# A change to a kernel

A Trainium2 kernel in raw Bass. Each change is traced through the code before it is run; then its result is given, and at the end why.

## The inputs

From the reference program:

~~~python
kernel_name = 'mk_adj_ffn_d2_adj_r2_99be3e'
~~~

The reference program's inputs, by name, type and shape:

~~~text
x: float32 [32, 256, 128]
adj: float32 [256, 256]
L0_gnn_bias_in: float32 [256, 128]
L0_gnn_bias_out: float32 [256, 128]
L0_gnn_gate_w_in: float32 [128, 1]
L0_gnn_gate_b_in: float32 [256, 1]
L0_gnn_gate_w_out: float32 [128, 1]
L0_gnn_gate_b_out: float32 [256, 1]
L0_gnn_loop_gate: float32 [128, 1]
L0_ffn_W1: float32 [128, 512]
L0_ffn_b1: float32 [512]
L0_ffn_Wg: float32 [512, 8]
L0_ffn_bg: float32 [8]
L0_ffn_Wd: float32 [8, 512, 128]
L0_ffn_bd: float32 [8, 128]
L1_gnn_Wg0: float32 [128, 128]
L1_gnn_bg0: float32 [128]
L1_gnn_Wg1: float32 [128, 128]
L1_gnn_bg1: float32 [128]
L1_gnn_Wih: float32 [4, 512, 128]
L1_gnn_Whh: float32 [4, 512, 128]
L1_gnn_bih: float32 [4, 512]
L1_gnn_bhh: float32 [4, 512]
L1_ffn_router_w: float32 [8, 128]
L1_ffn_w1: float32 [8, 341, 128]
L1_ffn_w2: float32 [8, 128, 341]
L1_ffn_w3: float32 [8, 341, 128]
~~~

## The kernel

This version passes the check below. Parts that the changes do not touch are left out, as marked.

~~~python
from contextlib import ExitStack, contextmanager
import concourse.bass as bass
from concourse import mybir
P = 128
F32 = mybir.dt.float32
I32 = mybir.dt.int32
U32 = mybir.dt.uint32
ALU = mybir.AluOpType
ACT = mybir.ActivationFunctionType
AX_X = mybir.AxisListType.X
PE_ENGINE = mybir.EngineType.PE
DVE_ENGINE = mybir.EngineType.DVE
# ... lines 13 to 26 left out
class RouteSems(HiddenSems):
    def __init__(self, xn, tr, xt, h, act, lg, st, flat, ranks, ranks_sb, mask, tiles, dest):
        super().__init__(tr, xt, h, act, lg)
        self.xn, self.st = xn, st
        self.flat, self.ranks, self.ranks_sb, self.mask, self.tiles, self.dest = flat, ranks, ranks_sb, mask, tiles, dest
# ... lines 32 to 35 left out
def build(nc, x, adj_t, bias_io, gate_w, gate_b, w1, b1, wg, bg, wd, bd, g0_w, g0_b, g1_w, g1_b, wih_t, whh_t, bih, bhh,
          router_t, up_t, down_t, out):
    TOK, D = x.shape
    NTILE = TOK // P
# ... lines 40 to 51 left out
    NH = NTILE // HALVES
# ... lines 53 to 58 left out
    READY = ((2 * NH - E + 1) // 8, (3 * NH - 2 * (E - 1)) // 8)
    GROUPS = list(range(READY[1])) + [CLOSED1 // 8] + list(range(READY[1], CLOSED1 // 8))
    def slot_of(i):
        return 8 * GROUPS[i // 8] + i % 8
    with ExitStack() as ctx:
# ... lines 64 to 73 left out
        X = sb("X", [P, NTILE, D])
# ... lines 75 to 79 left out
        xn = [sb(f"xn{u}", [P, 8, D]) for u in range(2)]
# ... lines 81 to 83 left out
        before = sb("before", [P, P])
# ... lines 85 to 116 left out
        MEAN = sb("MEAN", [P, NTILE])
        RSTD = sb("RSTD", [P, NTILE])
# ... lines 119 to 131 left out
        bank = [ctx.enter_context(nc.psum_tensor(f"bank{i}", [P, BANK], F32)) for i in range(8)]
# ... lines 133 to 179 left out
        def batch_of(g, batches):
            return [g < end for first, end in batches].index(True)
# ... lines 182 to 185 left out
        zt = [xn[u][:, :, :].rearrange("p t d -> p (t d)") for u in range(2)]
# ... lines 187 to 198 left out
        def route_sems(tag, hidden):
            return RouteSems(*(None if n in ("hidden", "gelu") and not hidden else sem(f"{tag}_{n}") for n in (
                "normed", "transposed", "copied", "hidden", "gelu", "logits", "staged",
                "softmax", "ranks", "ranks_copied", "mask", "tiles", "places")))
        rb, rd = route_sems("b1", True), route_sems("d1", False)
# ... lines 204 to 226 left out
        for half in range(HALVES):
# ... lines 228 to 242 left out
        b2_tr, b2_xt, b2_h, b2_act, b2_y, b2_yo = (sem("b2_" + n) for n in "tr xt h act y yo".split())
        r2 = HiddenSems(b2_tr, b2_xt, b2_h, b2_act, b2_y)
        b2_out = [sem("b2_out0"), sem("b2_out1")]
        NB2 = NSLOT0 // 4
# ... lines 247 to 250 left out
        c1_xn, c1_ax, c1_axc, c1_h, c1_hb, c1_hr, c1_z, c1_zc, c1_g, c1_f = (
# ... lines 252 to 257 left out
        zs = [view(R2, WK + (6 + u) * BANK, 4, P) for u in range(2)]
        l_x, l_g, l_act, l_ig, l_fc, l_c, l_tc, l_h = (sem("l_" + n) for n in "x g act ig fc c tc h".split())
        gb = [[view(R2, WK + (u * GATES + k) * BANK, BANK) for k in range(GATES)] for u in range(2)]
        cst = [view(R3, u * BANK, BANK) for u in range(2)]
        tcs = [view(R3, (2 + u) * BANK, BANK) for u in range(2)]
        hst = [view(R3, (4 + u) * BANK, BANK) for u in range(2)]
        t_tr, t_x, t_ln, t_rstd = (sem("t_" + n) for n in "transposed added stats rstd".split())
        r_cols = [[b[:, u * BANK:(u + 1) * BANK] for u in range(2)]
                  for b in (xt[1], xn[1][:, :, :].rearrange("p t d -> p (t d)"))]
        T_AT = {1: 1, 2: 2, 4: 3, 6: 4, 7: 5, 8: 6, 10: 7}
        XN_ACT_AT = {9: 0, 11: 2, 17: 4, 19: 5, 21: 6, 23: 7}
        XN_DVE_AT = {9: 1, 11: 3}
        R_AT = {12: 0, 13: 1, 14: 2, 15: 3, 22: 4, 24: 5, 25: 6, 26: 7}
# ... lines 271 to 279 stand in the diff
        d2_up_in = [sem(f"d2_up_in{j}") for j in range(8)]
        d2_meta, d2_meta_step = sem("d2_meta"), sem("d2_meta_step")
        RING = 7
        d2_out = [sem(f"d2_out{i}") for i in range(RING)]
        sl = [view(R3, u * KU * P, KU * P) for u in range(2)]
        hm = [view(R3, (2 + u) * KU * P, KU * P) for u in range(2)]
        lstm_w = [w[:, :, :].rearrange("p s n -> p (s n)") for w in (wih_sb, whh_sb)]
        wst = [BIG[:, j * 2 * UP:(j + 1) * 2 * UP] for j in range(4)]
        wst += [lstm_w[j // 2][:, (j % 2) * 2 * UP:(j % 2 + 1) * 2 * UP] for j in range(4)]
        xe = [view(XS, u * 8 * DR, 8, DR) for u in range(2)]
# ... lines 290 to 296 stand in the diff
        out_sem = sem("out_sem")
        GH = NH // MC
        Fb = [f.rearrange("p n b -> p b n") for f in F]
        lstm_steps = []
        for p, parts in ((1, 8), (2, 4), (3, 4), (4, 2)):
            nw = N // p
            edges = [nw * i // parts for i in range(parts + 1)]
            for i in range(0, parts, 2):
                for t in range(p):
                    for s in range(2):
                        lstm_steps.append((p, t, s, edges[i + s], edges[i + s + 1] - edges[i + s]))
        NL = len(lstm_steps)
# ... lines 309 to 315 left out
        gates_before, sums_before = [0], [0]
        for step in lstm_steps:
            gates_before.append(gates_before[-1] + len(gates_of(step[1])))
# ... lines 319 to 347 left out
        def wait_from(eng, semaphore, value):
            if not (isinstance(value, int) and value == 0):
# ... lines 350 to 357 left out
        def known_below(g, n):
            return isinstance(g, int) and g < n
        NGH = NG // HALVES
# ... lines 361 to 363 left out
        def _(sp):
            for g in range(NX):
                sp.dma_start(X[:, 8 * g:8 * g + 8, :],
                             x.rearrange("(t p) d -> p t d", p=P)[:, 8 * g:8 * g + 8, :]).then_inc(x_in[g], 16)
                if g == 0:
                    for dst, src in loads_a:
                        sp.dma_start(dst, src).then_inc(wa_in, 16)
            for dst, src in loads_b:
                sp.dma_start(dst, src).then_inc(wb_in, 16)
            for dst, src in loads_w:
                sp.dma_start(dst, src).then_inc(w_in, 16)
            sp.wait_ge(zero_ready, 1)
            sp.wait_ge(w_in, W_ALL)
            for rows in (sorted_in, expert_in):
                zv = rows.rearrange("(p n) d -> p (n d)", p=P)
                n = zv.shape[1]
                for i in range(0, n, ZW):
                    sp.dma_start(zv[:, i:min(i + ZW, n)], zero[:, 0:min(ZW, n - i)]).then_inc(zeroed, 16)
            def rows_of(rows, g, n):
                return rows[bass.ds(g * (n * P), n * P), :].rearrange("(t p) d -> p t d", p=P)
            def b2_store(g, k, u):
                sp.wait_ge(b2_yo, g + 1)
                sp.dma_start(rows_of(sorted_out, g, 4), yb[u]).then_inc(b2_out[u], 16)
            def b2_load(g, u):
                if not known_below(g, 2):
                    sp.wait_ge(b2_tr, g - 1)
                sp.dma_start(xs[u][:, 0:4, :], rows_of(sorted_in, g, 4)).then_inc(b2_in[u], 16)
# ... lines 391 to 393 left out
            sp.wait_ge(s_scat[0][0], 16 * NH)
            sp.wait_ge(a_t1, NA)
            b2_load(0, 0)
            b2_load(1, 1)
            run_pairs(sp, 2, B2A, b2_both)
            sp.wait_ge(s_scat[0][1], 16 * NH)
            run_pairs(sp, B2A, NB2, b2_both)
            for g in range(NB2 - 2, NB2):
                b2_store(g, g // 2, g % 2)
            sp.wait_ge(b2_y, NB2)
            sp.wait_ge(b2_yo, NB2)
            dv = down_sb.rearrange("p (e k d) -> p e k d", k=KU, d=D)
            for k in range(KU):
                sp.dma_start(dv[0:HC, :, k, :],
                             down_t[:, k * HC:(k + 1) * HC, :].rearrange("e p d -> p e d")).then_inc(up_in, 16)
            def d2_load(g):
                u = g % 2
                if g >= 2:
                    sp.wait_ge(d2_tr, 2 * (g - 1))
                    sp.wait_ge(d2_meta, g - 1)
                sp.dma_start(xe[u], rows_of(expert_in, GROUPS[g], 8)).then_inc(d2_in[u], 16)
            def d2_weights(g, first=0, end=8):
                at = slot_of(8 * g)
                _, er = nc.values_load_multi_w_load_instructions(
                    tile_e[0:1, at + first:at + end], engines=[SP_ENGINE], min_val=0, max_val=E - 1,
                    skip_runtime_bounds_check_because="clamped to the last expert where it is computed")
                for j in range(first, end):
                    if g > 0:
                        sp.wait_ge(d2_h, 8 * g - 7 + j)
                    elif j == 4:
# ... lines 424 to 441 stand in the diff
                                 X[:, t0:t0 + n, :]).then_inc(out_sem, 16)
            sp.wait_ge(rd.tiles, 1)
            d2_weights(0, 0, 4)
            sp.wait_ge(s_scat[1][0], 32 * NH)
            d2_load(0)
            d2_weights(0, 4, 8)
            d2_load(1)
            for g in range(1, ND2):
                if g + 1 < ND2 and g + 1 not in READY:
                    d2_load(g + 1)
                if g == READY[0]:
                    sp.wait_ge(rd.tiles, 2)
                elif g == READY[1]:
                    sp.wait_ge(rd.tiles, 3)
                d2_weights(g)
# ... lines 457 to 468 stand in the diff
            def step(ins):
                ins.then_inc(pool_step, 1)
                n_pool[0] += 1
                pool.wait_ge(pool_step, n_pool[0])
            pool.memset(zero, 0.0).then_inc(zero_ready, 1)
            step(pool.memset(ident[:, :], 0.0))
            step(pool.affine_select(out=ident[:, :], in_=ident[:, :], compare_op=ALU.not_equal, fill=1.0, base=0,
                                    pattern=[[-1, P]], channel_multiplier=1))
            pool.memset(wg_sb[:, :, E:QUAD], 0.0)
            pool.memset(gw_sb[:, 3:QUAD], 0.0)
            pool.memset(ones_row[:, :], 1.0)
            step(pool.memset(ones[:, :], 1.0))
# ... lines 481 to 489 left out
            def ln_finish(lo, hi, negated, done):
# ... lines 491 to 494 left out
                pool.tensor_tensor(d, me, mo, ALU.subtract)
                step(pool.tensor_tensor(v, ve, vo, ALU.add))
                pool.tensor_scalar(MEAN[:, lo:hi], s, 0.5, None, ALU.mult)
# ... lines 498 to 503 left out
                for i in range(3):
# ... lines 505 to 507 left out
                    ins = pool.tensor_tensor(RSTD[:, lo:hi], y, t, ALU.mult)
                    if i < 2 or negated:
                        step(ins)
                    y = RSTD[:, lo:hi]
                if negated:
                    step(pool.tensor_tensor(t, MEAN[:, lo:hi], RSTD[:, lo:hi], ALU.mult))
# ... lines 514 to 519 left out
            for g in range(LATE, NA):
                for t in range(8 * g, 8 * g + 8):
                    ins = pool.tensor_scalar(XN[:, t, :], X[:, t, :], MEAN[:, t:t + 1], RSTD[:, t:t + 1],
                                             ALU.subtract, ALU.mult)
# ... lines 524 to 527 left out
            def pause():
                step(pool.memset(pause_p[:, :], 0.0))
            def scatter(layer, half, r, K):
# ... lines 531 to 534 left out
                for t in range(half * NH, (half + 1) * NH):
                    if (layer, half) == (0, 0):
                        pool.wait_ge(rb.h, min(KH * (NG - 5) + 3 * t // 4, KH * NG))
# ... lines 538 to 540 left out
                    elif (layer, half) == (1, 0):
                        pool.wait_ge(l_h, NL + SCATTER_STEP + (NL - 1 - SCATTER_STEP) * t // NH)
                    for k in range(K):
                        pause()
# ... lines 545 to 547 left out
            def gather(half):
                done = (B2B, NB2)[half]
                pool.wait_ge(b2_out[0], 16 * (done - done // 2))
                pool.wait_ge(b2_out[1], 16 * (done // 2))
                pool.wait_ge(s_scat[0][half], 16 * NH)
                for t in range(half * NH, (half + 1) * NH):
                    i = t - half * NH
                    if half == 0:
                        pool.wait_ge(b2_h, KH * (B2B + 1) + 5 * i // 8)
                    elif i < 3 * NGH:
                        pool.wait_ge(c1_h, i // 3 + 1)
                    else:
                        pool.wait_ge(l_h, i - 3 * NGH + 1)
                    pause()
                    pool.indirect_dma_start(
# ... lines 563 to 569 stand in the diff
                    in_=yd[i // 8 % RING][:, i % 8, :], in_offset=None).then_inc(d2_out[i // 8 % RING], 16)
            for half in range(HALVES):
                scatter(0, half, rb, 1)
            for half in range(HALVES):
                gather(half)
            def t_finish(half, k, n):
                first = half * NGH + n * k
                pool.wait_ge(t_ln, first + n)
                ln_finish(4 * first, 4 * (first + n), half > 0, t_rstd)
            def rows_in(b):
                pool.wait_ge(rd.dest, b + 1)
# ... lines 581 to 587 stand in the diff
                        in_=XR[:, t - NH, :], in_offset=None).then_inc(s_scat[1][b], 16)
            for k in range(NGH // 2):
                t_finish(0, k, 2)
            scatter(1, 0, rd, 2)
            for i in range(HOME_FIRST):
                if i in LN_AT:
                    t_finish(1, LN_AT.index(i), NGH // 2)
                rows_home(i)
            rows_in(1)
            for i in range(HOME_FIRST, HOME_MORE):
                rows_home(i)
            rows_in(2)
            for i in range(HOME_MORE, 8 * ND2):
                pool.wait_ge(d2_h, min(HOME_REST + 5 * (i - HOME_MORE) // 8, 8 * ND2))
                rows_home(i)
        @block.scalar
        def _(act):
# ... lines 605 to 608 left out
            def z_norm(g):
                act.wait_ge(a_ln, batch_of(g, LN_BATCHES) + 1)
                for t in range(8 * g + 4, 8 * g + 8):
                    ins = act.activation(XN[:, t, :], X[:, t, :], ACT.Identity, scale=RSTD[:, t:t + 1], bias=NMR[:, t:t + 1])
# ... lines 613 to 665 left out
            def b1_copy(b):
                act.wait_ge(rb.tr, b + 1)
                act.activation(xt[b // 2 % 2][:, b % 2 * BANK:(b % 2 + 1) * BANK], bank[b % 2][:, :], ACT.Copy).then_inc(rb.xt, 1)
            def b1_gelu(b, c):
                act.wait_ge(rb.h, KH * b + c + 1)
                if c == 0 and b >= 2:
                    act.wait_ge(b1_part, b - 1)
                act.activation(Ht[b % 2][:, c, :], bank[2 + c % 2][:, :], ACT.Gelu, bias=b1_sb[:, c:c + 1]).then_inc(rb.act, 1)
            def b1_part_copy(b):
                act.wait_ge(b1_part, b + 1)
                if b >= 2:
                    act.wait_ge(rb.lg, b - 1)
# ... lines 678 to 690 left out
            for p in range(NA):
# ... lines 692 to 700 left out
                for c in range(KH):
# ... lines 702 to 712 left out
                    if c == 2 and p == NA // HALVES:
                        route_copies(0, rb, 0)
                    if c >= 2 and p + 1 < NA:
                        b1_copy(2 * p + c)
                if p == NA // HALVES:
                    route_exp(0, rb, 0)
            b1_part_copy(NG - 1)
            route_copies(0, rb, 1)
            route_exp(0, rb, 1)
            copy_xt(r2, 0, 0)
            def hidden_body(r):
                def body(g, k, u, first, last):
                    for c in range(KH):
                        act.wait_ge(r.h, KH * g + c + 1)
                        if c == 0 and not known_below(g, 2):
# ... lines 728 to 732 left out
            sweep(act, 0, NB2, hidden_body(r2))
# ... lines 734 to 739 left out
            def g_mixed(half, i):
                n = half * NGH + i
                act.wait_ge(c1_ax, n + 1)
# ... lines 743 to 767 left out
            for half in range(HALVES):
                act.wait_ge(b3_x, (half + 1) * NH)
                g_act(half)
                for n, (p, t, s, w0, cw) in enumerate(lstm_steps):
                    c = cw * GH
                    steps0, gates0 = half * NL, half * gates_before[NL]
                    if n >= 2:
                        act.wait_ge(l_h, steps0 + n - 1)
                    for i, k in enumerate(gates_of(t)):
                        act.wait_ge(l_g, gates0 + gates_before[n] + i + 1)
                        act.activation(gb[s][k][:, 0:c], bank[4 * s + k][:, 0:c], funcs[k],
                                       bias=lb_sb[:, (p - 1) * GATES + k:(p - 1) * GATES + k + 1]).then_inc(l_act, 1)
# ... lines 780 to 785 left out
                act.wait_ge(l_h, (half + 1) * NL)
# ... lines 787 to 791 left out
            def r_norm(g):
# ... lines 793 to 795 left out
                for t in range(4 * g, 4 * g + 4):
                    q = NH + t
                    ins = act.activation(XR[:, t, 0:D], X[:, q, :], ACT.Identity, scale=RSTD[:, q:q + 1],
                                         bias=NMR[:, q:q + 1])
                ins.then_inc(rd.xn, 1)
            def d2_act(i):
# ... lines 802 to 810 left out
                if j == 6 and g + 1 < ND2:
# ... lines 812 to 821 left out
            for i in range(8 * ND2):
                d2_act(i)
        @block.tensor
        def _(pe):
# ... lines 826 to 835 left out
            def z_transposes(g):
                for h in range(2):
# ... lines 838 to 843 left out
                    if g >= 4:
                        pe.wait_ge(rb.xt, 2 * ((g - 4) // 2) + h + 1)
# ... lines 846 to 897 left out
            def transposes4(g, u, r, rows, ready):
                pe.wait_ge(*ready)
                if not known_below(g, 2):
# ... lines 901 to 904 left out
            def hidden(r, g, u):
                pe.wait_ge(r.xt, g + 1)
                for c in range(KH):
                    if not known_below(g, 1):
# ... lines 909 to 917 left out
            def b1_transposes(b):
                pe.wait_ge(rb.xn, b // 2 + 1)
                pe.wait_ge(z_xt, min(8 + 4 * (b // 2), 2 * NA) - 1 + b % 2)
                if b >= 2:
                    pe.wait_ge(rb.xt, b - 1)
                for j in range(4):
                    tr = pe.transpose(bank[b % 2][:, j * P:(j + 1) * P], XN[:, 4 * b + j, :], ident[:, :])
                tr.then_inc(rb.tr, 1)
            def b1_up(b, c):
                n = KH * b + c
                if c == 0:
                    pe.wait_ge(rb.xt, b + 1)
                if n >= 2:
                    pe.wait_ge(rb.act, n - 1)
                pe.matmul(bank[2 + c % 2][:, :], w1_sb[:, c * P:(c + 1) * P], xt[b // 2 % 2][:, b % 2 * BANK:(b % 2 + 1) * BANK],
                          start=True, stop=True).then_inc(rb.h, 1)
            def b1_partial(b):
# ... lines 935 to 938 left out
                for c in range(KH):
                    pe.wait_ge(rb.act, KH * b + c + 1)
# ... lines 941 to 943 left out
            def b1_logits(b):
                pe.wait_ge(b1_part_sb, b + 1)
                if b > 0:
                    pe.wait_ge(rb.st, b)
# ... lines 948 to 951 left out
                tr.then_inc(rb.lg, 1)
# ... lines 953 to 956 left out
            for p in range(NA):
# ... lines 958 to 986 left out
                if p < 2:
                    if p > 0:
                        pe.wait_ge(rb.st, b)
                    z_gates(3 + p)
                b1_up(b + 1, 2)
                if p == NA // HALVES:
                    rank(0, rb, 0)
# ... lines 994 to 996 left out
                if p == NA // HALVES:
                    pe.wait_ge(rb.ranks_sb, 1)
                if p + 1 < NA:
                    b1_transposes(b + 3)
                b1_logits(b)
            b1_partial(NG - 1)
            b1_logits(NG - 1)
            pe.wait_ge(rb.xt, NG)
            rank(0, rb, 1)
            pe.wait_ge(a_mul, NA)
            pe.wait_ge(rb.st, NG)
            pe.wait_ge(w_in, W_ALL)
            transposes4(0, 0, r2, xs, (b2_in[0], 16))
            def b2_pe(g, k, u, first, last):
# ... lines 1011 to 1016 stand in the diff
                er = load_experts(4 * g, 4)
                if not known_below(g, 2):
                    pe.wait_ge(b2_yo, g - 1)
                for c in range(KH):
                    pe.wait_ge(b2_act, KH * g + c + 1)
                    for j in range(4):
                        mm = pe.matmul(bank[6 + u][:, j * P:(j + 1) * P], Ht[u][:, c, j * P:(j + 1) * P],
                                       wd_sb[:, c, bass.ds(er[j] * D, D)],
                                       start=(c == 0 and j == 0), stop=(c == KH - 1), skip_group_check=True)
                mm.then_inc(b2_y, 1)
            sweep(pe, 0, NB2, b2_pe)
            def t_transposes(half, g, target):
                if g == 0:
                    pe.wait_ge(l_h, (half + 1) * NL)
                for j in range(4):
                    tr = pe.transpose(target[:, j * P:(j + 1) * P],
                                      Fb[half][:, MC * g + j // MC, j % MC * P:(j % MC + 1) * P], ident[:, :])
                tr.then_inc(t_tr, 1)
            def r_transposes(half, g, target):
                if half == 0:
                    pe.wait_ge(rd.xn, g + 1)
                elif g in XN_DVE_AT.values():
                    pe.wait_ge(rd_xn_dve, list(XN_DVE_AT.values()).index(g) + 1)
                else:
                    pe.wait_ge(rd.xn, NGH + list(XN_ACT_AT.values()).index(g) + 1)
# ... lines 1042 to 1050 left out
            def g_mix(half, i):
                n = half * NGH + i
                pe.wait_ge(c1_xn, n + 1)
                if n > 0:
                    pe.wait_ge(c1_axc, n)
                for b in range(2):
                    for m in range(MC):
                        mm = pe.matmul(bank[0][:, b * N:(b + 1) * N], xn[i % 2][:, MC * b + m, :], adj_sb[:, m, :],
                                       start=(m == 0), stop=(m == MC - 1))
                mm.then_inc(c1_ax, 1)
# ... lines 1061 to 1069 left out
                if n > 0:
                    pe.wait_ge(c1_zc, n)
                for j in range(4):
                    mm = pe.matmul(bank[2][:, j * P:(j + 1) * P], h1[i % 2][:, j * P:(j + 1) * P], g1_sb[:, :],
                                   start=True, stop=True)
                mm.then_inc(c1_z, 1)
            def g_out(half, i):
                n = half * NGH + i
                pe.wait_ge(c1_zc, n + 1)
                if n > 0:
                    pe.wait_ge(c1_f, n)
                for b in range(2):
                    for m in range(MC):
# ... lines 1083 to 1105 stand in the diff
                        r_transposes(0, i - 3, bank[5])
                        r_transposes(0, i - 2, bank[6])
                    if half > 0 and i >= 4 and i % 2 == 0:
                        if i >= 6:
# ... lines 1110 to 1115 stand in the diff
                    c = cw * GH
                    steps0, gates0 = half * NL, half * gates_before[NL]
                    xin = nodes_of(half, p, t, w0, cw)
                    if n >= 2:
                        pe.wait_ge(l_act, gates0 + gates_before[n - 1])
                    if half > 0 and n == 1:
                        pe.wait_ge(t_x, NGH)
                        pe.wait_ge(rd.xt, NGH)
                        pe.wait_ge(rd.st, NGH)
                    if half > 0 and n == 8:
                        rank(1, rd, 0)
                    if half > 0 and n == 10:
                        pe.wait_ge(rd.ranks_sb, 1)
# ... lines 1129 to 1167 left out
            def d2_pe(i):
                g, j = i // 8, i % 8
                if i - 2 == 8 * READY[0]:
                    pe.wait_ge(rd.tiles, 2)
                if i - 2 == 8 * (READY[1] + 1):
                    pe.wait_ge(rd.tiles, 3)
                if i >= 2:
                    er = load_experts(slot_of(i - 2), 1)
                if i in R_AT:
                    r = R_AT[i]
                    if r == 0:
                        pe.wait_ge(t_x, 2 * NGH)
# ... lines 1180 to 1187 left out
                if j == 6 and g + 1 < ND2:
                    d2_transposes(g + 1, 0)
                if i in T_AT:
                    pe.wait_ge(t_x, NGH + T_AT[i])
                    t_transposes(1, T_AT[i], bank[1])
# ... lines 1193 to 1200 left out
            pe.wait_ge(l_act, HALVES * gates_before[NL])
            pe.wait_ge(rd.tiles, 1)
            pe.wait_ge(up_in, 16 * KU)
            t_transposes(1, 0, bank[1])
            d2_transposes(0, 0)
            d2_transposes(0, 1)
            for i in range(8 * ND2):
                d2_pe(i)
            er = load_experts(slot_of(8 * ND2 - 2), 2)
            for j in (6, 7):
                d2_down(8 * (ND2 - 1) + j, j, er[j - 6], False)
        @block.vector
        def _(dve):
            def L(ins):
                link(dve, ins)
            def ln_finish(lo, hi):
# ... lines 1217 to 1219 left out
                dve.tensor_tensor(d, me, mo, ALU.subtract)
                L(dve.tensor_tensor(v, ve, vo, ALU.add))
                dve.tensor_scalar(MEAN[:, lo:hi], s, 0.5, None, ALU.mult)
# ... lines 1223 to 1228 left out
                for i in range(3):
                    L(dve.tensor_tensor(t, y, y, ALU.mult))
                    L(dve.scalar_tensor_tensor(t, t, -0.5, v, ALU.mult, ALU.mult))
                    L(dve.scalar_tensor_tensor(RSTD[:, lo:hi], t, 1.5, y, ALU.add, ALU.mult))
                    y = RSTD[:, lo:hi]
            def z_stats(g):
                dve.wait_ge(x_in[g], 16)
                for t in range(8 * g, 8 * g + 8):
                    ins = dve.bn_stats(ST[:, t, :], X[:, t, :])
                ins.then_inc(a_st, 1)
            def norm_tiles(first, end, done):
                for t in range(first, end):
                    ins = dve.tensor_scalar(XN[:, t, :], X[:, t, :], MEAN[:, t:t + 1], RSTD[:, t:t + 1], ALU.subtract, ALU.mult)
# ... lines 1242 to 1276 left out
            def a_finish(g):
# ... lines 1278 to 1281 left out
                xv = X[:, 8 * g:8 * g + 8, :]
                dve.scalar_tensor_tensor(xv, t1, 0.0, xv, ALU.max, ALU.add).then_inc(a_x, 1)
                dve.wait_ge(a_x, g + 1)
                for t in range(8 * g, 8 * g + 8):
                    ins = dve.bn_stats(ST[:, t, :], X[:, t, :])
                ins.then_inc(a_st2, 1)
            def b1_norm(g):
# ... lines 1289 to 1293 left out
                norm_tiles(8 * g, 8 * g + 8, rb.xn)
            def b1_store(b):
                dve.wait_ge(rb.lg, b + 1)
# ... lines 1297 to 1300 left out
                dve.tensor_tensor(rows, rows, bcast(bg_sb[:, :], 1, 4), ALU.add).then_inc(rb.st, 1)
# ... lines 1302 to 1305 left out
            dve.scalar_tensor_tensor(NMR[:, 0:8], MEAN[:, 0:8], -1.0, RSTD[:, 0:8], ALU.mult, ALU.mult).then_inc(a_ln, 1)
# ... lines 1307 to 1334 left out
            def t_add(half, g, source):
                n = half * NGH + g
                xv = X[:, 4 * n:4 * n + 4, :]
                dve.wait_ge(t_tr, n + 1)
                dve.tensor_tensor(xv, source[:, :].rearrange("p (a b) -> p a b", b=P), xv, ALU.add).then_inc(t_x, 1)
            def t_stats(half, g):
                n = half * NGH + g
                dve.wait_ge(t_x, n + 1)
                for t in range(4 * n, 4 * n + 4):
                    ins = dve.bn_stats(ST[:, t, :], X[:, t, :])
                ins.then_inc(t_ln, 1)
            def r_norm(half, g, done):
# ... lines 1347 to 1351 left out
                for t in range(4 * g, 4 * g + 4):
                    q = half * NH + t
                    ins = dve.tensor_scalar(XR[:, t, 0:D], X[:, q, :], MEAN[:, q:q + 1], RSTD[:, q:q + 1],
                                            ALU.subtract, ALU.mult)
# ... lines 1356 to 1361 left out
            class Places:
                def __init__(self, layer, b, r, K, tiles, staged):
                    self.w, self.b, self.r, self.K = space[layer, b], b, r, K
                    self.lo, self.hi = tiles
# ... lines 1366 to 1369 left out
                def scores(self):
# ... lines 1371 to 1374 left out
                    dve.tensor_tensor(by_token(w.exps), lg, bcast(top, 2, E), ALU.subtract).then_inc(r.flat, 1)
# ... lines 1376 to 1401 left out
                def weights(self, part):
# ... lines 1403 to 1421 left out
                    else:
                        L(dve.tensor_copy(meta[:, :, D], p1))
                        L(dve.tensor_tensor(meta[:, :, D + 1], p2, p1, ALU.subtract))
# ... lines 1425 to 1433 left out
            class OpenPlaces(Places):
                def counts(self, part):
# ... lines 1436 to 1438 left out
                    if part == 0:
                        dve.wait_ge(self.r.ranks_sb, b + 1)
                        L(dve.tensor_tensor_scan(flat(w.cum), ones_row[:, 0:E * nt], flat(w.tot), 0.0, ALU.mult, ALU.add))
                        L(dve.tensor_tensor(start, w.cum[:, :, 0], w.tot[:, :, 0], ALU.subtract))
                        L(dve.tensor_tensor(count, w.cum[:, :, nt - 1], start, ALU.subtract))
# ... lines 1444 to 1446 left out
                        else:
                            L(dve.tensor_tensor(base, count, room, ALU.subtract))
                            L(dve.tensor_tensor(w.w2, bcast(base, 2, nt), bcast(iota_t[:, 0:nt], 1, E), ALU.is_gt))
                        L(dve.tensor_reduce(n, w.w2, AX_X, ALU.add))
                    elif part == 1:
# ... lines 1452 to 1454 left out
                        if b < 2:
                            L(dve.tensor_tensor(low, end, n, ALU.subtract))
                            L(dve.scalar_tensor_tensor(low, low, float(P), start, ALU.mult, ALU.subtract))
                            L(dve.scalar_tensor_tensor(edge, n, float(P), start, ALU.mult, ALU.add))
                            L(dve.scalar_tensor_tensor(rest, n, -float(P), count, ALU.mult, ALU.add))
                        if b == 0:
                            L(dve.tensor_tensor(high, open_row[:, :], edge, ALU.subtract))
                        elif b == 1:
                            L(dve.tensor_tensor(high, opened, edge, ALU.subtract))
                        else:
                            L(dve.tensor_tensor(low, opened, start, ALU.subtract))
                            L(dve.tensor_tensor(edge, start, room, ALU.add))
                            L(dve.tensor_tensor(base, end, n, ALU.subtract))
                            L(dve.scalar_tensor_tensor(high, base, float(P), edge, ALU.mult, ALU.subtract))
                        L(dve.tensor_tensor(high, high, low, ALU.subtract))
# ... lines 1470 to 1473 left out
                    elif b == 1:
# ... lines 1475 to 1477 left out
                        L(dve.tensor_tensor(high2, past, over, ALU.subtract))
                        L(dve.scalar_tensor_tensor(high2, high2, float(P), room, ALU.mult, ALU.subtract))
                        L(dve.tensor_tensor(high2, high2, opened, ALU.subtract))
                        L(dve.tensor_tensor(edge2, edge, room, ALU.add))
                def carries(self):
# ... lines 1483 to 1487 left out
                    L(dve.tensor_tensor(room, room, rest, ALU.subtract))
                    L(dve.scalar_tensor_tensor(room, over, float(P), room, ALU.mult, ALU.add))
                def places(self):
                    w, nt = self.w, self.nt
                    low, high, edge, edge2, high2 = (small[:, i, :] for i in (4, 5, 6, 10, 11))
                    L(dve.tensor_tensor(w.w1, w.cum, w.tot, ALU.subtract))
# ... lines 1494 to 1512 left out
                def table(self):
                    b, end, past = self.b, small[:, 3, :], carry[:, 2, :]
                    first, last = ((0, 2 * NH), (8 * READY[0], 3 * NH), (8 * READY[1], CLOSED1))[b]
                    known = slice(first, (8 * READY[0], 8 * READY[1], CLOSED1)[b])
# ... lines 1517 to 1530 left out
                    dve.tensor_copy(tile_e[:, known], te1[:, known]).then_inc(self.r.tiles, 1)
                    dve.wait_ge(self.r.tiles, b + 1)
            class SharedPlaces(Places):
                def counts(self):
# ... lines 1535 to 1539 left out
                    L(dve.tensor_tensor(start, w.cum[:, :, 0], w.tot[:, :, 0], ALU.subtract))
                    L(dve.tensor_tensor(count, w.cum[:, :, NH - 1], start, ALU.subtract))
# ... lines 1542 to 1544 left out
                    else:
                        L(dve.tensor_tensor(base, count, room, ALU.subtract))
# ... lines 1547 to 1549 left out
                    if self.b == 0:
                        L(dve.tensor_tensor(low, end, n, ALU.subtract))
                        L(dve.scalar_tensor_tensor(low, low, float(P), start, ALU.mult, ALU.subtract))
# ... lines 1553 to 1556 left out
                        L(dve.tensor_tensor(base, past, room, ALU.subtract))
                    else:
                        L(dve.tensor_scalar(end, end, past[:, E - 1:E], None, ALU.add))
                        L(dve.tensor_tensor(low, opened, start, ALU.subtract))
                        L(dve.tensor_tensor(edge, start, room, ALU.add))
                        L(dve.tensor_tensor(base, end, n, ALU.subtract))
                    L(dve.scalar_tensor_tensor(high, base, float(P), edge, ALU.mult, ALU.subtract))
                    L(dve.tensor_tensor(high, high, low, ALU.subtract))
                def places(self):
                    w = self.w
                    low, high, edge = (small[:, i, :] for i in (4, 5, 6))
                    L(dve.tensor_tensor(w.w1, w.cum, w.tot, ALU.subtract))
# ... lines 1569 to 1573 left out
                def table(self):
# ... lines 1575 to 1582 left out
                    if half == 0:
                        L(dve.tensor_reduce(t, ends, AX_X, ALU.add))
                        L(dve.scalar_tensor_tensor(opened, n, -float(P), count, ALU.mult, ALU.add))
                        L(dve.scalar_tensor_tensor(room, room, float(P), opened, ALU.mult, ALU.subtract))
                        L(dve.scalar_tensor_tensor(opened, base, float(P), opened, ALU.mult, ALU.add))
                        dve.tensor_copy(tile_e[:, 0:CLOSED0], te0[:, 0, 0:CLOSED0]).then_inc(self.r.tiles, 1)
                    else:
# ... lines 1590 to 1597 left out
                        dve.tensor_copy(tile_e[:, CLOSED0:nslot], t).then_inc(self.r.tiles, 1)
                    dve.wait_ge(self.r.tiles, half + 1)
            in_b = [SharedPlaces(0, half, rb, 1, (half * NH, (half + 1) * NH), (half + 1) * NGH) for half in range(HALVES)]
            assert NH <= NL - 3 and HALVES == 2
            in_d = [OpenPlaces(1, b, rd, 2, tiles, tiles[1] // 4) for b, tiles in enumerate(BATCHES)]
# ... lines 1603 to 1632 left out
            b1_store(NG - 1)
            in_b[1].begin()
            dve.wait_ge(w_in, W_ALL)
            L(dve.tensor_tensor(lb_sb[:, :], bih_sb[:, :], bhh_sb[:, :], ALU.add))
            def b3_tile(t):
                if t % 8 == 0:
                    dve.wait_ge(s_gath[t // 8], 16 * 8)
                dve.scalar_tensor_tensor(X[:, t, :], XN[:, t, :], GT[:, t:t + 1], X[:, t, :], ALU.mult,
                                         ALU.add).then_inc(b3_x, 1)
                if t % 2 == 1:
                    dve.wait_ge(b3_x, t + 1)
                    for q in (t - 1, t):
                        dve.bn_stats(ST[:, q, :], X[:, q, :]).then_inc(b3_t, 1)
# ... lines 1646 to 1652 stand in the diff
                dve.wait_ge(b2_y, g + 1)
                if not known_below(g, 2):
                    dve.wait_ge(b2_out[u], 16 * k)
                for j in range(4):
                    ins = dve.tensor_tensor(yb[u][:, j, :], bank[6 + u][:, j * P:(j + 1) * P],
                                            bd_sb[:, bass.ds(er[j] * D, D)], ALU.add)
                ins.then_inc(b2_yo, 1)
                ahead_of_end = NB2 - g if isinstance(g, int) else NB2
                if 2 <= ahead_of_end <= 5:
                    for t in range((5 - ahead_of_end) * NH // 4, (6 - ahead_of_end) * NH // 4):
                        b3_tile(t)
                if ahead_of_end == 2:
                    b3_finish(0)
            in_b[1].counts()
            in_b[1].places()
            in_b[1].rows(0)
# ... lines 1669 to 1683 stand in the diff
                if n >= 2:
                    dve.wait_ge(c1_hr, n - 1)
                dve.tensor_tensor(hb[i % 2].rearrange("p (b n) -> p b n", n=N),
                                  bank[1][:, :].rearrange("p (b n) -> p b n", n=N),
                                  bcast(bga_sb[:, :], 1, 2), ALU.add).then_inc(c1_hb, 1)
            def g_bias1(half, i):
                n = half * NGH + i
                dve.wait_ge(c1_z, n + 1)
                if n >= 2:
                    dve.wait_ge(c1_g, n - 1)
# ... lines 1694 to 1712 stand in the diff
                    if half > 0 and i >= 4 and i % 2 == 0:
                        r_store(0, i - 4, 2, bank[7])
                for u in range(2):
# ... lines 1716 to 1721 stand in the diff
                    dve.wait_ge(l_act, seen + 2)
                    if t == 0:
                        dve.tensor_tensor(cc, gi, gg, ALU.mult).then_inc(l_c, 1)
                    else:
                        dve.tensor_tensor(gi, gi, gg, ALU.mult).then_inc(l_ig, 1)
                        dve.wait_ge(l_act, seen + 3)
                        dve.tensor_tensor(gf, gf, cc, ALU.mult).then_inc(l_ig, 1)
                        dve.wait_ge(l_ig, 2 * (half * sums_before[NL] + sums_before[n]) + 2)
                        dve.tensor_tensor(cc, gi, gf, ALU.add).then_inc(l_c, 1)
                    dve.wait_ge(l_act, seen + len(gates_of(t)))
                    dve.wait_ge(l_tc, steps0 + n + 1)
                    if t == p - 1:
                        dve.tensor_tensor(nodes_of(half, p, t, w0, cw), go.rearrange("p (w b) -> p w b", b=GH),
# ... lines 1735 to 1766 left out
                    if half == 0 and n == NL - 3:
                        b3_finish(1)
            def d2_rows_out(i):
                g, j = i // 8, i % 8
                dve.wait_ge(d2_y, i + 1)
                if j == 0 and g >= RING:
                    dve.wait_ge(d2_out[g % RING], 128 * (g // RING))
                dve.tensor_scalar(yd[g % RING][:, j, :], bank[6 + j % 2][:, 0:D], slot_gate[:, i:i + 1], None,
# ... lines 1775 to 1792 left out
            def d3_add(i, k):
                t0, n = D3_BLOCKS[i]
                xv = X[:, t0:t0 + n, :]
                if k == 0:
                    dve.wait_ge(y_in[i], 16)
                else:
                    dve.wait_ge(d3_x, 2 * i + 1)
                dve.tensor_tensor(xv, both[i][:, :, k, :], xv, ALU.add).then_inc(d3_x, 1)
# ... lines 1801 to 1825 left out
            for g in range(ND2):
                dve.wait_ge(d2_meta, g + 1)
                for j in range(8):
                    i = 8 * g + j
                    if i == 0:
                        t_add(1, 0, bank[1])
# ... lines 1832 to 1836 left out
                    if i in T_AT:
                        t_add(1, T_AT[i], bank[1])
                    if i in R_AT:
                        r_store(1, R_AT[i], 1, bank[1])
                    if i >= 2:
                        d2_rows_out(i - 2)
                    if i == 0:
                        t_stats(1, 0)
                    if i in T_AT:
                        t_stats(1, T_AT[i])
                    if i in XN_DVE_AT:
                        r_norm(1, XN_DVE_AT[i], rd_xn_dve)
                    for b, at in ROUTE_AT.items():
                        if at <= i < at + 15:
# ... lines 1851 to 1861 stand in the diff
    import numpy as np
    c = np.ascontiguousarray
    N = i["adj"].shape[0]
    E, H, C = i["L1_ffn_w1"].shape
    S, G4, Dh = i["L1_gnn_Wih"].shape
    x = c(i["x"].reshape(-1, i["x"].shape[-1]))
    pad = -H % (-(-H // 128))
    up1, up3 = (np.pad(np.transpose(i[n], (0, 2, 1)), ((0, 0), (0, 0), (0, pad))) for n in ("L1_ffn_w1", "L1_ffn_w3"))
    return dict(
        x=x, adj_t=c(i["adj"].T),
        bias_io=c(np.concatenate([i["L0_gnn_bias_in"], i["L0_gnn_bias_out"]], axis=1)),
        gate_w=c(np.concatenate([i["L0_gnn_gate_w_in"], i["L0_gnn_gate_w_out"], i["L0_gnn_loop_gate"]], axis=1)),
# ... lines 1874 to 1898 left out
~~~

## The check

Each version is built for the chip and then run in the instruction-level simulator with its race detector on. The run must end, and the outputs must be finite and agree with the reference within bounds. A version can fail by a data race, a semaphore race, a deadlock, NaN or inf, wrong values, a read of memory that it has not written, or a refusal by the build. The simulator fills memory that was never written with NaN and refuses most reads of bytes that still belong to an earlier tile.

## Change 1, to the kernel above

~~~diff
--- before.py
+++ after.py
@@ -271,9 +271,10 @@
         ROUTE_AT = {1: 16, 2: 30}
         HOME_FIRST, LN_AT, IN_AT, HOME_MORE, HOME_REST = 24, (2, 7), (28, 52), 29, 72
         ND2 = NS // 8
-        HALF_GROUPS = (READY[1] + 1, ND2)
-        D3_LOAD = ND2 - 3
-        D3_ADD = 8 * (ND2 - 2)
+        D3_GROUPS = (READY[1] + 1, 3 * NH // 8 + 1, ND2)
+        D3_LOAD_AT = (ND2 - 4, ND2 - 2)
+        D3_ADD_AT = {8 * ND2 - 20 + 2 * n: (n // 2, n % 2) for n in range(8)}
+        D3_ADD_AT |= {8 * ND2 - 5: (4, 0), 8 * ND2 - 3: (4, 1), 8 * ND2 - 2: (5, 0), 8 * ND2 - 1: (5, 1)}
         d2_in = [sem("d2_in0"), sem("d2_in1")]
         d2_tr, d2_xt, d2_h, d2_silu, d2_m, d2_y, d2_yo = (
             sem("d2_" + n) for n in "tr xt h silu m y yo".split())
@@ -290,7 +291,7 @@
         yd = [view(R2, i * 8 * D, 8, D) for i in range(RING)]
         NF = NH // 8
         D3_BLOCKS = [(8 * i, 8) for i in range(NX - 1)] + [(NTILE - 8, 4), (NTILE - 4, 4)]
-        D3_OF = (range(NF), range(NF, len(D3_BLOCKS)))
+        D3_OF = (range(NF), range(NF, NF + NF // 2), range(NF + NF // 2, len(D3_BLOCKS)))
         both = [view(R1, t0 % NH * 2 * D, n, 2, D) for t0, n in D3_BLOCKS]
         y_in = [sem(f"y_in{i}") for i in range(len(D3_BLOCKS))]
         d3_x = sem("d3_x")
@@ -424,18 +425,18 @@
                         sp.wait_ge(l_g, HALVES * gates_before[NL])
                     sp.dma_start(wst[j], up_t[bass.ds(er[j - first], 1), :, :].rearrange("a p n -> p (a n)")).then_inc(d2_up_in[j], 16)
             home = expert_out[PADS:PADS + 2 * TOK, :].rearrange("(p t k) d -> p t k d", p=P, k=2)
-            def d3_load(half):
+            def d3_load(b):
                 sp.wait_ge(s_scat[1][1], 16 * NH)
                 sp.wait_ge(s_scat[1][2], 16 * NH)
                 for i in range(RING):
-                    sp.wait_ge(d2_out[i], 128 * len(range(i, HALF_GROUPS[half], RING)))
-                if half > 0:
-                    sp.wait_ge(d3_x, 2 * NF)
-                for i in D3_OF[half]:
+                    sp.wait_ge(d2_out[i], 128 * len(range(i, D3_GROUPS[b], RING)))
+                if b > 0:
+                    sp.wait_ge(d3_x, 2 * b * (NF // 2))
+                for i in D3_OF[b]:
                     t0, n = D3_BLOCKS[i]
                     sp.dma_start(both[i], home[:, t0:t0 + n, :, :]).then_inc(y_in[i], 16)
-            def d3_store(half):
-                for i in D3_OF[half]:
+            def d3_store(b):
+                for i in D3_OF[b]:
                     t0, n = D3_BLOCKS[i]
                     sp.wait_ge(d3_x, 2 * i + 2)
                     sp.dma_start(out.rearrange("(t p) d -> p t d", p=P)[:, t0:t0 + n, :],
@@ -457,12 +458,13 @@
                 if g + 1 in READY:
                     sp.wait_ge(s_scat[1][1 + READY.index(g + 1)], 16 * NH)
                     d2_load(g + 1)
-                if g == D3_LOAD:
-                    d3_load(0)
+                if g in D3_LOAD_AT:
+                    d3_load(D3_LOAD_AT.index(g))
                 if g == ND2 - 1:
                     d3_store(0)
-            d3_load(1)
             d3_store(1)
+            d3_load(2)
+            d3_store(2)
             sp.wait_ge(out_sem, 16 * len(D3_BLOCKS))
         @block.gpsimd
         def _(pool):
@@ -563,7 +565,6 @@
                         out=XN[:, t, :], out_offset=None, in_=sorted_out[0:4 * done * P, :],
                         in_offset=bass.IndirectOffsetOnAxis(ap=dest_i[:, 0, t:t + 1], axis=0)).then_inc(s_gath[t // 8], 16)
             def rows_home(i):
-                pause()
                 pool.wait_ge(d2_yo, i + 1)
                 pool.indirect_dma_start(
                     out=expert_out, out_offset=bass.IndirectOffsetOnAxis(ap=slot_row[:, i:i + 1], axis=0),
@@ -581,7 +582,6 @@
                 lo, hi = BATCHES[b]
                 for i in range(2 * (hi - lo)):
                     t, k = lo + i // 2, i % 2
-                    pause()
                     pool.wait_ge(d2_h, IN_AT[b - 1] + 5 * i // 8)
                     pool.indirect_dma_start(
                         out=expert_in, out_offset=bass.IndirectOffsetOnAxis(ap=dest_i[:, k, t:t + 1], axis=0),
@@ -1011,6 +1011,8 @@
                 hidden(r2, g, u)
                 if first:
                     pe.wait_ge(rb.ranks_sb, HALVES)
+                    pe.wait_ge(rb.tiles, 1)
+                if known_below(g, 2) and g > 0:
                     pe.wait_ge(rb.tiles, HALVES)
                 if not last:
                     transposes4(g + 1, 1 - u, r2, xs, (b2_in[1 - u], 16 * (k + (1 if u == 0 else 2))))
@@ -1083,23 +1085,25 @@
                         mm = pe.matmul(bank[3][:, b * N:(b + 1) * N], zs[i % 2][:, MC * b + m, :], adj_sb[:, m, :],
                                        start=(m == 0), stop=(m == MC - 1))
                 mm.then_inc(c1_g, 1)
-            pe.wait_ge(b2_yo, NB2)
             for half in range(HALVES):
                 if half > 0:
-                    pe.wait_ge(l_act, half * gates_before[NL])
+                    pe.wait_ge(l_act, gates_before[NL - 1])
                 for i in range(NGH + 3):
                     if i < NGH:
                         g_mix(half, i)
                     if 2 <= i < NGH + 2:
                         g_second(half, i - 2)
-                    if half > 0 and i < NGH:
-                        if i > 0:
-                            pe.wait_ge(t_x, i)
+                    if half > 0 and 2 <= i < NGH:
+                        pe.wait_ge(t_x, i)
                         t_transposes(0, i, bank[4])
                     if 3 <= i:
                         g_out(half, i - 3)
                     if 1 <= i <= NGH:
                         g_hidden(half, i - 1)
+                    if half > 0 and i == 1:
+                        pe.wait_ge(l_act, gates_before[NL])
+                        t_transposes(0, 0, bank[4])
+                        t_transposes(0, 1, bank[5])
                     if half > 0 and i >= 3 and i % 2 == 1:
                         if i >= 5:
                             pe.wait_ge(rd.xt, i - 3)
@@ -1110,6 +1114,8 @@
                             pe.wait_ge(rd.st, i - 4)
                         r_logits(0, i - 4, bank[7], 0)
                         r_logits(0, i - 3, bank[7], 4 * E)
+                if half == 0:
+                    pe.wait_ge(b2_yo, NB2)
                 pe.wait_ge(c1_f, (half + 1) * NGH)
                 pe.wait_ge(c1_zc, (half + 1) * NGH)
                 for n, (p, t, s, w0, cw) in enumerate(lstm_steps):
@@ -1646,7 +1652,19 @@
             def b3_finish(half):
                 dve.wait_ge(b3_t, (half + 1) * NH)
                 ln_finish(half * NH, (half + 1) * NH)
+            def g_norm(half, i):
+                n = half * NGH + i
+                if n >= 2:
+                    dve.wait_ge(c1_ax, n - 1)
+                for j in range(4):
+                    q = 4 * n + j
+                    ins = dve.tensor_scalar(xn[i % 2][:, j, :], X[:, q, :], MEAN[:, q:q + 1], RSTD[:, q:q + 1],
+                                            ALU.subtract, ALU.mult)
+                ins.then_inc(c1_xn, 1)
             def b2_dve(g, k, u, first, last):
+                if isinstance(g, int) and g == NB2 - 1:
+                    g_norm(0, 0)
+                    g_norm(0, 1)
                 _, er = nc.values_load_multi_w_load_instructions(
                     tile_e[0:1, bass.ds(4 * g, 4)], engines=[DVE_ENGINE], min_val=0, max_val=E - 1,
                     skip_runtime_bounds_check_because="clamped to the last expert where it is computed")
@@ -1669,15 +1687,6 @@
             in_b[1].table()
             in_b[1].weights(0)
             sweep(dve, 0, NB2, b2_dve, 2, behind=5)
-            def g_norm(half, i):
-                n = half * NGH + i
-                if n >= 2:
-                    dve.wait_ge(c1_ax, n - 1)
-                for j in range(4):
-                    q = 4 * n + j
-                    ins = dve.tensor_scalar(xn[i % 2][:, j, :], X[:, q, :], MEAN[:, q:q + 1], RSTD[:, q:q + 1],
-                                            ALU.subtract, ALU.mult)
-                ins.then_inc(c1_xn, 1)
             def g_bias0(half, i):
                 n = half * NGH + i
                 dve.wait_ge(c1_h, n + 1)
@@ -1694,19 +1703,22 @@
                 dve.tensor_tensor(zs[i % 2], bank[2][:, :].rearrange("p (a b) -> p a b", b=P),
                                   bcast(g1b_sb[:, :], 1, 4), ALU.add).then_inc(c1_zc, 1)
             for half in range(HALVES):
-                g_norm(half, 0)
-                g_norm(half, 1)
                 for i in range(NGH + 3):
                     if 2 <= i < NGH + 2:
                         g_bias1(half, i - 2)
-                    if half > 0 and i < NGH:
+                    if half > 0 and 2 <= i < NGH:
                         t_add(0, i, bank[4])
                     if half > 0 and i >= 3 and i % 2 == 1:
                         r_norm(0, i - 3, rd.xn)
                         r_norm(0, i - 2, rd.xn)
                     if 1 <= i <= NGH:
                         g_bias0(half, i - 1)
-                    if half > 0 and i < NGH:
+                    if half > 0 and i == 1:
+                        t_add(0, 0, bank[4])
+                        t_add(0, 1, bank[5])
+                        t_stats(0, 0)
+                        t_stats(0, 1)
+                    if half > 0 and 2 <= i < NGH:
                         t_stats(0, i)
                     if i + 2 < NGH:
                         g_norm(half, i + 2)
@@ -1716,6 +1728,8 @@
                     dve.wait_ge(b2_out[u], 16 * (NB2 // 2))
                 for n, (p, t, s, w0, cw) in enumerate(lstm_steps):
                     c = cw * GH
+                    if half == 0 and n >= NL - 2:
+                        g_norm(1, n - (NL - 2))
                     gi, gf, gg, go = (gb[s][k][:, 0:c] for k in range(GATES))
                     cc, tc = cst[s][:, 0:c], tcs[s][:, 0:c]
                     steps0, seen = half * NL, half * gates_before[NL] + gates_before[n]
@@ -1851,11 +1865,11 @@
                             d2_route(in_d[b], i - at)
                     if 4 <= j < 7 and g + 1 < ND2:
                         d2_slots(g + 1, j - 4)
-                    if D3_ADD <= i < D3_ADD + 4 * NF and i % 2 == 0:
-                        d3_add((i - D3_ADD) // 4, (i - D3_ADD) // 2 % 2)
+                    if i in D3_ADD_AT:
+                        d3_add(*D3_ADD_AT[i])
             for i in (8 * ND2 - 2, 8 * ND2 - 1):
                 d2_rows_out(i)
-            for i in D3_OF[1]:
+            for i in D3_OF[2]:
                 for k in range(2):
                     d3_add(i, k)
 def layouts(i):
~~~

### Trace

1. The hunks, in order.
- Constants: `HALF_GROUPS`, `D3_LOAD`, `D3_ADD` become `D3_GROUPS` (3 entries), `D3_LOAD_AT` and the dict `D3_ADD_AT`.
- `D3_OF`: three ranges of blocks over `both` (R1).
- SP: `d3_load(b)`, `d3_store(b)`, with waits on `d2_out` and `d3_x`; new call places.
- Pool: `pause()` leaves `rows_home` and `rows_in`.
- PE `b2_pe`: `rb.tiles` 1 at the first group, `HALVES` at group 1.
- PE graph: the `b2_yo` wait moves behind half 0's graph loop; half 1 starts at `l_act` `gates_before[NL - 1]`; `t_transposes(0, 0)` and `(0, 1)` go to i == 1, banks 4 and 5.
- DVE: `g_norm(0, 0..1)` into the last `b2_dve`, `g_norm(1, 0..1)` into half 0's last two LSTM steps; `t_add` and `t_stats` follow the PE order.

2. Sizes. `D3_ADD_AT` has blocks 0..3 and then 4, 5, and `range(NF)` must equal 0..3, so NF = 4, NH = 32, NX = 8, nine blocks, NGH = 8. `D3_OF` is 0-3, 4-5, 6-8. The adds run 0..3, 4, 5 in the loop and `D3_OF[2]` = 6..8 after it: each block once, both k, in order, as `2 * i + 1` and `2 * i + 2` on `d3_x` need.

3. Reuse of `both`. Offset is `t0 % NH`, so blocks 4, 5 overlie 0, 1, and 6, 7, 8 overlie 2, 3. `d3_load(1)` waits `d3_x` for 2·1·2 = 4, both adds of blocks 0 and 1. `d3_load(2)` waits 8, all of 0..3. Stores read X, not `both`. The overlay is closed by `sp.wait_ge(d3_x, 2 * b * (NF // 2))`.

4. Are the rows of blocks 4, 5 (token tiles 32..47) home after 13 groups? Each later batch has NH scatters, `2 * (hi - lo)` = 32, so batch 1 is tiles 32..47. `table` bounds batch 1 by `3 * NH` = 96 slots. `GROUPS` is a ready prefix, then the group at `CLOSED1 // 8` holding open tiles, then the rest. Thirteen groups are closed groups 0..11 (slots 0..95) plus the open group. A leftover takes a new closed tile only when its open tile is full, so closed tiles of 96 tiles' worth of rows stay within 96. Part of `places` is left out; the printed bounds agree.

5. Deadlock at SP? E = 8 would give READY = (7, 10), and 17 groups is taken as ND2. `d3_load(0)` at g = 13 needs 11 groups home: row 87, which waits `d2_h` 72 + 5·58//8 = 108. Slot 107 is in group 13; `d2_weights(13)` and `d2_load(14)` precede it. DVE first needs `y_in` at i = 116. `d3_load(1)` at g = 15 needs row 103: `d2_h` 72 + 46 = 118, in group 14, and `d3_x` 4, at i = 122 in group 15, whose weights are already issued. `d2_weights(16)` needs `d2_h` at most 128, while DVE stops for `y_in[4]` only at 131. Then `d3_store(0)` (i = 130), `d3_store(1)` (i = 135), `d3_load(2)`. Every wait has its increments ahead of it; one more group merely shifts the numbers.

6. `d2_out` counts: ring slot i needs all 128 per group, and DVE refills `yd` only after `d2_out[g % RING]` is full, so no later group can stand in for an earlier one.

7. The pauses removed were a memset of `pause_p` with a wait on `pool_step`; `n_pool` is counted at build, so values stay consistent. Sources remain guarded by `d2_yo` and `rd.dest`. No data passes through `pause_p` in these lines.

8. PE in `b2_pe`. Group 0 loads `tile_e[0:4]`, written by half 0's `tile_e[:, 0:CLOSED0]` with `rb.tiles` 1. Group 1 waits 2 before its `load_experts`. This needs `sweep` to pass 1 as an int; `sweep` is left out, though the body's other `known_below(g, 2)` tests fit that. Bank reuse after `rank` is held by `rb.ranks_sb` HALVES, kept. Could group 1's Ht or xt now overwrite routing scratch? `space` is left out; `in_b[1].weights(0)` already runs after the tiles increment, so the old wait did not guard all that scratch.

9. `g_norm(0, *)` at NB2-1. `b3_finish(0)` ran at ahead_of_end 2, that is NB2-2, after tiles 24..31. Its RSTD ends in a linked write, and `b3_tile` waited on `b3_x`, so X, MEAN and RSTD are done. `behind=5` makes this g an int, as the printed 2..5 test requires. If `xs` shared bytes with `xn`, the last transposes are issued in the body of NB2-2 before `b2_y` reaches NB2-1, which DVE has waited for.

10. `b2_yo` moved. PE now writes bank 0 while DVE may read bank 7. The half-0 graph uses banks 0..3 only. Their ACT readers ended: `hidden` waits `r.xt`, and the last y matmul waits all `b2_act`. Could ACT's graph buffers touch `yb`? In the earlier order the graph already ran with `b2_out` unwaited until the LSTM, so both `yb` were still being stored then. LSTM banks 4..7 come after the moved wait.

11. `g_norm(1, *)` at n = 34, 35 (NL = 8+8+12+8 = 36). `b3_finish(1)` ends n = 33. For n = 8 it waits `c1_ax` 7, group 6, the last reader of `xn[0]`; for 9, `c1_ax` 8. Buffers are free, and `c1_xn` stays in order.

12. Half 1 on PE. `gates_before[NL - 1]` means steps 0..34 are read; step 35 has s = 1, banks 4..7. i = 0 writes bank 0 only. At i = 1 `g_mix` waits `c1_axc` 9, which ACT gives after `act.wait_ge(l_h, (half + 1) * NL)`. `zs` overlies `gb[1][2..3]`; it is written by DVE after that same chain. Banks 4, 5 follow `l_act` `gates_before[NL]`, and `t_transposes` for g == 0 waits `l_h`.

13. i = 2: `t_x` 2 before bank 4 is rewritten. i = 3: `t_x` 3, then bank 5 for `r_transposes`, whose earlier reader `t_add(0, 1)` is counted in `t_x` 2. DVE at i = 1: `g_bias0` (PE issued `g_hidden` first), two adds, stats; Pool's `t_finish(0, 0, 2)` gets `t_ln` 2 before `r_norm` at i = 3. No cycle; `t_tr` order is 0, 1, 2.

14. Nothing found fails. The riskiest new access is PE writing bank 0 for half 1 while ACT still reads the last LSTM step; the s = 1 banks and `pe.wait_ge(l_act, gates_before[NL])` ahead of banks 4, 5 close it. What stays open is hidden: `sweep`, `space`, part of `places`. The version is expected to pass.

Verdict before the run: it passes the check (chance of passing: 82 in 100).

### Result

The version passed the check. It also gave the right result on a Trainium2 chip.

## Why change 1 passed

A near version failed with a data race:

~~~text
RaceCondition: Single-core race (core 0)
WRITE(sb_X) without proper synchronization with prior op READ(sb_X) that updates out_sem to 64, but this WRITE only waited on out_sem >= 0. The prior op is SDMA packets on HWDGE queue of SP (qSPDynamicHW) engines 0,1,2,3,4,5,6,7,8,9,10,11,12,13,14,15 (#255 on engine 0).
Prior Instruction I-1402 :  SP DMACopy wait:S[d3_x]>=8 out=[dt.float32@out_set+393216:[[128, 128], [16384, 8], [1, 128]]] in=[dt.float32@sb_X_set+3072:[[8192, 128], [128, 8], [1, 128]]] queue=qSPDynamicHW mode=Copy oob_is_err=True cce_op=AluOpType.bypass single_packet=False ant_dge_precooked=True  update:S[out_sem]+=16
[cut]
~~~

From that version to this one:

~~~diff
--- before.py
+++ after.py
@@ -274,5 +274,5 @@
         D3_GROUPS = (READY[1] + 1, 3 * NH // 8 + 1, ND2)
         D3_LOAD_AT = (ND2 - 4, ND2 - 2)
-        D3_ADD_AT = {8 * ND2 - 18 + 2 * n: (n // 2, n % 2) for n in range(8)}
+        D3_ADD_AT = {8 * ND2 - 20 + 2 * n: (n // 2, n % 2) for n in range(8)}
         D3_ADD_AT |= {8 * ND2 - 5: (4, 0), 8 * ND2 - 3: (4, 1), 8 * ND2 - 2: (5, 0), 8 * ND2 - 1: (5, 1)}
         d2_in = [sem("d2_in0"), sem("d2_in1")]
~~~

The easiest place to break is the final adds. `d3_add` raises `d3_x` once per call, and `d3_store` waits on a bare count: `sp.wait_ge(d3_x, 2 * i + 2)`. That count names block i only if DVE issues the adds in block order, both k of each. This version does: the comprehension from `8 * ND2 - 20` places (3, 0) at -8 and (3, 1) at -6, ahead of `8 * ND2 - 5: (4, 0)`.

The near version starts at -18, so (3, 0) falls at -6 and (3, 1) at -4. `8 * ND2 - 5: (4, 0)` slips between them. `d3_x` is then 7 after (3, 0) and 8 after (4, 0), and (3, 1) makes it 9. The store of block 3 waits for 8 and is released before (3, 1) writes X.

The message fits: `wait:S[d3_x]>=8`, source `sb_X_set+3072` = 24·128, eight tiles, so tiles 24..31, block 3; `out_sem` 64 = 16·4, the fourth store. The message prints no writer; likely it is `d3_add(3, 1)`.

The rule, from the code: a counting semaphore marks one item only while increments come in item order. On a chip (not run) the store could send out X without the second addend. `d3_load(2)`, whose own wait is also for 8, is not exposed: on SP it comes after `d3_store(1)`, which waits for `d3_x` 12, so all twelve adds of the loop are done by then.

The trace in hindsight. The forecast was right. Step 2 decided it: "each block once, both k, in order, as `2 * i + 1` and `2 * i + 2` on `d3_x` need". That order is just what the near version lacks; step 3 relies on it for the overlay in `both`. Step 14 ranked another access as the riskiest.

Step 5 rests on taken values, E = 8 and ND2 = 17; with them its counts recompute: rows 87 and 103 need `d2_h` 108 and 118, and the adds fall at i = 122, 130, 131 and 135. Steps 4, 8 and 9 lean on left-out `places`, `space` and `sweep`; the pass fits them but prints none of those lines.

To carry over. When a table of issue times schedules work whose completion is read as a running count, sort its keys by time and check that items come out in the order the `wait_ge` thresholds assume, above all where two ranges of the table meet.
